# A change to a kernel

A Trainium2 kernel in Tile for eight cores. Each change is traced through the code before it is run; then its result is given, and at the end why.

## The inputs

From the reference program:

~~~python
kernel_name = 'mk_conv_attn_hybrid_d2_conv_nchw512_r2_e72106'
~~~

The reference program's inputs, by name, type and shape, before any split over the cores:

~~~text
x: bfloat16 [4, 256, 32, 32]
L0_conv_wq: bfloat16 [32, 256]
L0_conv_bq: bfloat16 [32]
L0_conv_wk: bfloat16 [32, 256]
L0_conv_bk: bfloat16 [32]
L0_conv_wv: bfloat16 [256, 256]
L0_conv_bv: bfloat16 [256]
L0_conv_gamma: bfloat16 [1]
L1_attn_W1: bfloat16 [256, 256]
L1_attn_W2: bfloat16 [256, 256]
L1_attn_bias: bfloat16 [256]
L1_ffn_expert_sel: bfloat16 [32, 256]
L1_ffn_keys: bfloat16 [32, 256, 64]
L1_ffn_values: bfloat16 [32, 64, 256]
~~~

## The kernel

This version passes the check below.

~~~python
import ml_dtypes
import numpy as np
import concourse.bass as bass
import concourse.tile as tile
from concourse import mybir
from concourse.libnrt import PhysicalAddress, get_dma_mask_from_physical, logical_to_physical_core_id
F32 = mybir.dt.float32
BF16 = mybir.dt.bfloat16
ACTF = mybir.ActivationFunctionType
ALU = mybir.AluOpType
AX = mybir.AxisListType
def input_shard_spec():
    return {"x": (("core_a", "core_b"), None, None, None)}
def _tables():
    t = np.zeros((128, 416), np.float32)
    t[:, 0:128] = np.eye(128)
    m = np.arange(128)[:, None]
    n = np.arange(128)[None, :]
    d = n - m
    t[:, 128:256] = np.where((d > 0) & (d <= 32), d, 0)
    i = np.arange(32)[:, None]
    j = np.arange(32)[None, :]
    prev = np.where(j <= i, 32 + j - i, 0)
    t[96:128, 256:288] = prev
    t[0, 288:416] = 1.0
    halo = np.zeros((2, 128, 32), np.float32)
    halo[1, 0:32, :] = prev
    return t.astype(ml_dtypes.bfloat16), halo.astype(ml_dtypes.bfloat16)
def _phys(arm, rank):
    return logical_to_physical_core_id(arm.logical - arm.logical % 8 + rank, arm.node_id_4, trn_type="TRN2")
def route(arm, rank):
    to = _phys(arm, 0)
    return PhysicalAddress.from_phys(to, node_id=arm.node_id_4), get_dma_mask_from_physical(_phys(arm, rank), to)
def inc_total(arm, ranks):
    return sum(route(arm, r)[1].bit_count() for r in ranks)
class Step:
    def __init__(self, alts, after=(), key=None, get=None, put=None, chain=True):
        self.alts, self.after, self.key, self.get, self.put, self.chain = alts, after, key, get, put, chain
def PE(dur, **kw):
    return Step([("PE", dur)], **kw)
def ACT(dur, **kw):
    return Step([("ACT", dur)], **kw)
def DVE(dur, **kw):
    return Step([("DVE", dur)], **kw)
def EVAC(cols, **kw):
    return Step([("ACT", cols / 1200 + 0.05), ("DVE", cols / 960 + 0.065)], **kw)
CROSS, SAME = 0.2, 0.13
class Lister:
    def __init__(self, times, slots):
        self.free = {"PE": 0.0, "ACT": 0.0, "DVE": 0.0}
        self.t = {k: (v, "DMA") for k, v in times.items()}
        self.pools = {k: [0.0] * n for k, n in slots.items()}
        self.heads = []
    def add(self, prio, gen):
        head = [prio, gen, None, None]
        self._next(head, first=True)
    def _next(self, head, eng=None, first=False):
        try:
            head[2] = next(head[1]) if first else head[1].send(eng)
        except StopIteration:
            if not first:
                self.heads.remove(head)
            return
        if first:
            self.heads.append(head)
    def _lat(self, end, src, eng):
        if src == "DMA":
            return end
        return end + (CROSS if src != eng else 0.0 if eng == "PE" else SAME)
    def _start(self, head, eng):
        st = head[2]
        t = 0.0
        if st.chain and head[3] is not None:
            t = self._lat(*head[3], eng)
        for k in st.after:
            if k not in self.t:
                return None
            t = max(t, self._lat(*self.t[k], eng))
        if st.get:
            if not self.pools[st.get]:
                return None
            t = max(t, min(self.pools[st.get]))
        return max(t, self.free[eng])
    def run(self):
        while self.heads:
            cand = []
            for h in self.heads:
                best = None
                for eng, dur in h[2].alts:
                    start = self._start(h, eng)
                    if start is not None and (best is None or start + dur < best[0] + best[2] - 1e-9):
                        best = (start, eng, dur)
                if best:
                    cand.append((best[0], best[1], best[2], h))
            assert cand, [(h[0], h[2].after, h[2].get) for h in self.heads]
            first = min(cand, key=lambda c: c[0])
            same = [c for c in cand if c[1] == first[1] and c[0] <= first[0] + 0.04]
            start, eng, dur, h = min(same, key=lambda c: (c[3][0], c[0]))
            st = h[2]
            if st.get:
                pool = self.pools[st.get]
                pool.remove(min(pool))
            end = start + dur
            self.free[eng] = end
            h[3] = (end, eng)
            if st.key is not None:
                self.t[st.key] = (end, eng)
            if st.put:
                self.pools[st.put].append(end + CROSS)
            self._next(h, eng)
        return max(self.free.values())
def kernel(tc, ins, outs):
    nc = tc.nc
    x = ins["x"]
    out = outs[0]
    ctab, htab = _tables()
    ctab_d = nc.inline_tensor(ctab, name="ctab")
    htab_d = nc.inline_tensor(htab, name="htab")
    half_pe = nc.tensor.partition_id() % 2
    with (
        tc.sbuf_pool(name="const", bufs=1) as cp,
        tc.sbuf_pool(name="work", bufs=4) as wp,
        tc.psum_pool(name="big", bufs=3) as pbig,
        tc.psum_pool(name="acc", bufs=3) as pacc,
        tc.psum_pool(name="sm", bufs=2) as psm,
    ):
        warm = cp.tile([128, 512], BF16, name="warm")
        nc.vector.memset(warm[:], 0.0)
        rows = cp.tile([128, 2, 256], BF16, name="rows")
        nc.vector.memset(rows[:], 0.0)
        eps = cp.tile([128, 1], F32, name="eps")
        nc.vector.memset(eps[:], 1e-5)
        lnh = cp.tile([128, 256], BF16, name="lnh")
        nc.vector.memset(lnh[:], 0.0)
        ident = cp.tile([128, 128], BF16, name="ident")
        nc.gpsimd.memset(ident[:], 1.0)
        nc.gpsimd.affine_select(
            out=ident[:], in_=ident[:], pattern=[[-1, 128]], compare_op=ALU.is_equal, fill=0.0, base=0,
            channel_multiplier=1,
        )
        x_sb = cp.tile([128, 2, 1024], BF16, name="x_sb")
        xf = x[0].rearrange("(k c) h w -> c k (h w)", k=2)
        wq = cp.tile([32, 256], BF16, name="wq")
        wk = cp.tile([32, 256], BF16, name="wk")
        nc.scalar.dma_start(out=wk[:], in_=ins["L0_conv_wk"][:, :])
        for k in range(2):
            nc.sync.dma_start(out=x_sb[:, k, :], in_=xf[:, k, :])
        nc.sync.dma_start(out=wq[:], in_=ins["L0_conv_wq"][:, :])
        bqk = cp.tile([128, 2], BF16, name="bqk")
        nc.gpsimd.dma_start(out=bqk[:, 1:2], in_=bass.AP(ins["L0_conv_bk"], 0, [[0, 4], [1, 32], [1, 1]]))
        nc.gpsimd.dma_start(out=bqk[:, 0:1], in_=bass.AP(ins["L0_conv_bq"], 0, [[0, 4], [1, 32], [1, 1]]))
        nc.scalar.preload_act_table_set("natural_log_exp_and_others")
        wv = cp.tile([128, 2, 256], BF16, name="wv")
        nc.sync.dma_start(out=wv[:], in_=ins["L0_conv_wv"][:, :].rearrange("(k o) c -> o k c", k=2))
        gam_b = cp.tile([128, 1], BF16, name="gam_b")
        nc.gpsimd.dma_start(out=gam_b[:], in_=bass.AP(ins["L0_conv_gamma"], 0, [[0, 128], [1, 1]]))
        nc.gpsimd.dma_start(out=rows[0:1, 0, :], in_=ins["L0_conv_bv"][:].unsqueeze(0))
        nc.gpsimd.dma_start(out=rows[0:1, 1, :], in_=ins["L1_attn_bias"][:].unsqueeze(0))
        mask = cp.tile([128, 4], F32, name="mask")
        nc.gpsimd.memset(mask[:], 1.0)
        nc.gpsimd.affine_select(
            out=mask[:], in_=mask[:], pattern=[[-32, 4]], compare_op=ALU.is_ge, fill=0.0, base=0, channel_multiplier=1
        )
        nc.gpsimd.affine_select(
            out=mask[:], in_=mask[:], pattern=[[32, 4]], compare_op=ALU.is_ge, fill=0.0, base=31, channel_multiplier=-1
        )
        ct = cp.tile([128, 416], BF16, name="ct")
        nc.sync.dma_start(out=ct[:], in_=ctab_d[:, :])
        half_sp = nc.sync.partition_id() % 2
        mh = cp.tile([128, 32], BF16, name="mh")
        nc.sync.dma_start(out=mh[:], in_=htab_d[bass.ds(half_sp, 1), :, :].rearrange("a p n -> p (a n)"))
        w1 = cp.tile([128, 2, 256], BF16, name="w1")
        nc.sync.dma_start(out=w1[:], in_=ins["L1_attn_W1"][:, :].rearrange("(k d) e -> d k e", k=2))
        w2 = cp.tile([128, 2, 256], BF16, name="w2")
        nc.sync.dma_start(out=w2[:], in_=ins["L1_attn_W2"][:, :].rearrange("(k d) e -> d k e", k=2))
        sel = cp.tile([32, 256], BF16, name="sel")
        nc.sync.dma_start(out=sel[:], in_=ins["L1_ffn_expert_sel"][:, :])
        keys = cp.tile([128, 2, 2048], BF16, name="keys")
        kv = ins["L1_ffn_keys"][:, :, :].rearrange("e (k d) h -> d k e h", k=2)
        for k in range(2):
            nc.sync.dma_start(out=keys[:, k, :].rearrange("d (e h) -> d e h", e=32), in_=kv[:, k, :, :])
        vals = cp.tile([128, 16, 256], BF16, name="vals")
        nc.sync.dma_start(
            out=vals[:],
            in_=ins["L1_ffn_values"][:, :, :].rearrange("e h v -> (e h) v").rearrange("(p j) v -> p j v", j=16),
        )
        IM = ct[:, 0:256]
        mprev = ct[:, 256:288]
        e0 = ct[:, 288:416]
        wkT = cp.tile([128, 2, 32], BF16, name="wkT")
        wqT = cp.tile([128, 2, 128], BF16, name="wqT")
        ksb = cp.tile([128, 32, 8], BF16, name="ksb")
        ksf = ksb[:].rearrange("p v k -> p (v k)")
        qa = cp.tile([128, 3, 128], BF16, name="qa")
        qb = cp.tile([128, 2, 128], BF16, name="qb")
        qcs = [cp.tile([128, 4, 128], BF16, name=f"qc{i}") for i in range(3)]
        for t in qcs:
            nc.gpsimd.memset(t[:], 0.0)
        qs = cp.tile([128, 384], BF16, name="qs")
        qw = [qa[:, i] for i in range(3)] + [qb[:, i] for i in range(2)] + [qcs[i // 4][:, i % 4] for i in range(12)]
        vT = [cp.tile([128, 2, 256], BF16, name=f"vT{g}") for g in range(4)]
        wvT = cp.tile([128, 2, 256], BF16, name="wvT")
        gam = cp.tile([128, 1], F32, name="gam")
        nc.gpsimd.tensor_copy(gam[:], gam_b[:])
        selT = cp.tile([128, 2, 32], BF16, name="selT")
        ln2T = [cp.tile([128, 2, 256], BF16, name=f"ln2T{i}") for i in range(2)]
        G = [cp.tile([128, 256], BF16, name=f"G{i}") for i in range(2)]
        every = cp.tile([128, 8, 2, 2, 256], BF16, name="every")
        ob = every[:, 0]
        sx = []
        for n in range(4):
            t = cp.tile([128, 38], F32, name=f"sx{n}")
            nc.gpsimd.memset(t[:, 32:38], 3.0)
            sx.append(t)
        lns = {-1: lnh}
        t2s = {}
        x4 = x_sb[:].rearrange("p k (h w) -> p k w h", h=32)
        xv = x_sb[:].rearrange("p k (m a) -> p k a m", a=8)
        keysj = keys[:].rearrange("d k (p j) -> d k j p", j=16)
        i32 = ident[0:32, 0:32]
        def mm(dst, lhsT, rhs, start, stop=False, **kw):
            nc.tensor.matmul(dst, lhsT=lhsT, rhs=rhs, start=start, stop=stop, skip_group_check=True, **kw)
        def copy(eng, dst, src):
            if eng == "ACT":
                nc.scalar.copy(dst, src)
            else:
                nc.vector.tensor_copy(dst, src)
        def prologue():
            pw = psm.tile([128, 512], F32, name="ps_warm", tag="sm")
            def warmup(n, reps):
                for _ in range(reps):
                    mm(pw[:, 0:n], warm[:, 0:128], warm[:, 0:n], True, True)
            yield PE(1.1, after=["warm"], get="sm")
            mm(pw[:, 0:256], warm[:, 0:128], warm[:, bass.ds(half_pe * 256, 256)], True, True)
            warmup(512, 2)
            warmup(128, 1)
            yield PE(0.06, after=["wk"], get="acc", key="wkp")
            pt = pacc.tile([128, 512], F32, name="ps_t", tag="acc")
            for k in range(2):
                mm(pt[:, k * 32 : k * 32 + 32], wk[:, k * 128 : k * 128 + 128], i32, k == 0, True)
            yield PE(0.45)
            warmup(128, 4)
            yield ACT(0.1, after=["wkp"], put="acc", key="wkT", chain=False)
            nc.scalar.copy(wkT[:].rearrange("p k o -> p (k o)"), pt[:, 0:64])
            yield PE(0.85, after=["x0", "wkT"], get="acc")
            pk = pacc.tile([128, 512], F32, name="ps_k", tag="acc")
            for k in range(2):
                if k == 1:
                    yield PE(0.85, after=["x1"], key="kp", put="sm")
                for j in range(4):
                    mm(
                        pk[32 * j : 32 * j + 32, 0:256], wkT[:, k, :], x_sb[:, k, 256 * j : 256 * j + 256],
                        k == 0, k == 1, tile_position=(0, 32 * j),
                    )
            yield PE(0.25, after=["wq"], get="sm", key="tq")
            pt = psm.tile([128, 512], F32, name="ps_tq", tag="sm")
            for k in range(2):
                kc = slice(k * 128, k * 128 + 128)
                mm(pt[:, k * 128 : k * 128 + 128], wq[:, kc], i32.unsqueeze(1).to_broadcast([32, 4, 32]), k == 0, True)
            yield DVE(0.39, after=["kp"], key="ksb", put="acc", chain=False)
            nc.vector.tensor_scalar(
                ksb[:].rearrange("p v k -> p k v"), pk[:, 0:256].rearrange("p (k v) -> p k v", k=8),
                bqk[:, 1:2], None, ALU.add,
            )
            yield ACT(0.27, put="sm", key="wqT", after=["tq"], chain=False)
            nc.scalar.copy(wqT[:].rearrange("p k o -> p (k o)"), pt[:, 0:256])
            yield PE(0.18, get="acc", key="qp0")
            pq = [pacc.tile([128, 512], F32, name="ps_q", tag="acc")]
            qparts = [
                (0, slice(0, 32), lambda k: x4[:, k, 15, :], True),
                (0, slice(32, 160), lambda k: x4[:, k, bass.ds(half_pe * 16, 4), :], False),
                (1, slice(0, 384), lambda k: x4[:, k, bass.ds(half_pe * 16 + 4, 12), :], True),
            ]
            for q, sl, rhs, first in qparts:
                if q == 1:
                    yield PE(0.4, get="acc", key="qp1")
                    pq.append(pacc.tile([128, 512], F32, name="ps_q", tag="acc"))
                for k in range(2):
                    mm(pq[q][:, sl], wqT[:, k, :], rhs(k), k == 0 and first, k == 1)
            def spread(dst, src, nw):
                nc.vector.scalar_tensor_tensor(
                    dst.rearrange("p w (h j) -> p (w h) j", j=4), src.unsqueeze(2).to_broadcast([128, nw * 32, 4]),
                    bqk[:, 0:1], mask[:].unsqueeze(1).to_broadcast([128, nw * 32, 4]), ALU.add, ALU.mult,
                )
            yield DVE(0.53, after=["qp0"], key="qa", chain=False)
            spread(qa[:], pq[0][:, 0:96], 3)
            yield DVE(0.4, after=["qp0"], key="qb", put="acc", chain=False)
            spread(qb[:], pq[0][:, 96:160], 2)
            yield ACT(0.46, after=["qp1"], key="qs", put="acc", chain=False)
            nc.scalar.activation(qs[:], pq[1][:, 0:384], ACTF.Identity, bias=bqk[:, 0:1])
            for i in range(3):
                for j in range(4):
                    sl = slice(32 * j, 32 * j + 32)
                    nc.gpsimd.tensor_copy(
                        qcs[i][sl].rearrange("p w (h j) -> p (w h) j", j=4)[:, :, j], qs[sl, i * 128 : i * 128 + 128]
                    )
                t = sched.t["qs"][0] + 0.3 + 0.8 * (i + 1)
                sched.t[f"qc{i}"] = (t, "POOL")
        def vproj():
            yield PE(0.3, after=["wv", "tq"], get="sm")
            ps = psm.tile([128, 512], F32, name="ps_wv", tag="sm")
            psv = ps[:].rearrange("p (k o) -> p k o", k=2)
            for k in range(2):
                for o in range(2):
                    mm(psv[:, k, o * 128 : o * 128 + 128], wv[:, o, k * 128 : k * 128 + 128], ident[:],
                       k == 0 and o == 0, True)
            eng = yield EVAC(512, put="sm", key="wvT")
            copy(eng, wvT[:], psv)
            for g in range(4):
                for a in range(2):
                    yield PE(0.36, after=["wvT", "ct", "qp1"], get="sm" if a == 0 else None, chain=False, key=("vp", g))
                    if a == 0:
                        ps = psm.tile([128, 512], F32, name="ps_v", tag="sm")
                    dst = ps[:, a * 256 : a * 256 + 256]
                    for k in range(2):
                        mm(dst, xv[:, k, 2 * g + a, :], wvT[:, k, :], k == 0 and a == 0)
                    mm(dst, e0, rows[:, 0, :], False, True)
                eng = yield EVAC(512, put="sm", key=("v", g))
                psv = ps[:].rearrange("p (a c) -> p a c", a=2)
                if eng == "ACT":
                    nc.scalar.activation(vT[g][:], psv, ACTF.Copy, scale=gam[:])
                else:
                    nc.vector.tensor_scalar(vT[g][:], psv, gam[:], None, ALU.mult)
            yield PE(0.1, after=["sel"], get="sm")
            ps = psm.tile([128, 512], F32, name="ps_sel", tag="sm")
            for k in range(2):
                mm(ps[:, k * 32 : k * 32 + 32], sel[:, k * 128 : k * 128 + 128], i32, k == 0, True)
            eng = yield EVAC(64, put="sm", key="sel_t")
            copy(eng, selT[:], ps[:, 0:64].rearrange("p (k o) -> p k o", k=2))
        def normalize(dst, t, np_, tag, key, put=None):
            yield DVE(0.331)
            st = wp.tile([128, 6], F32, name="st" + tag)
            nc.vector.bn_stats(st[:np_], t)
            yield DVE(0.075)
            mv = wp.tile([128, 2], F32, name="mv" + tag)
            nc.vector.bn_aggr(mv[:np_], st[:np_])
            nm = wp.tile([128, 1], F32, name="nm" + tag)
            nc.gpsimd.tensor_scalar(nm[:np_], mv[:np_, 0:1], -1.0, None, ALU.mult)
            yield ACT(0.188)
            lv = wp.tile([128, 1], F32, name="lv" + tag)
            nc.scalar.activation(lv[:np_], mv[:np_, 1:2], ACTF.Ln, bias=eps[:np_])
            yield ACT(0.094)
            rs = wp.tile([128, 1], F32, name="rs" + tag)
            nc.scalar.activation(rs[:np_], lv[:np_], ACTF.Exp, scale=-0.5)
            eng = yield Step([("DVE", 0.452), ("ACT", 0.77)], key=key, put=put)
            if eng == "DVE":
                nc.vector.tensor_scalar(dst, t, mv[:np_, 0:1], rs[:np_], ALU.subtract, ALU.mult)
            else:
                nb = wp.tile([128, 1], F32, name="nb" + tag)
                nc.scalar.activation(nb[:np_], nm[:np_], ACTF.Copy, scale=rs[:np_])
                nc.scalar.activation(dst, t, ACTF.Identity, scale=rs[:np_], bias=nb[:np_])
        def halo(Ah):
            yield PE(1.2, after=[("v", g) for g in range(4)] + [("A", 0)], get="sm")
            T = psm.tile([128, 512], F32, name="Th", tag="sm")
            for k in range(2):
                mm(T[0:32, k * 128 : k * 128 + 128], x_sb[:, k, 480:512], ident[:], k == 0)
            for k8 in range(8):
                mm(T[0:32, 0:256], Ah[:, 0, :, k8], vT[k8 // 2][:, k8 % 2, :], False, k8 == 7)
            yield from normalize(lnh[0:32, :], T[0:32, 0:256], 32, "h", ("ln", -1), put="sm")
        def chunk(n):
            w0 = 1 + 4 * n
            banks = []
            if n == 0:
                banks = [(0, [0], "qa"), (1, [1, 2], "qa"), (3, [3, 4], "qb")]
            else:
                banks = [(0, [w0, w0 + 1], f"qc{n - 1}"), (2, [w0 + 2, w0 + 3], f"qc{n - 1}")]
            nt = 5 if n == 0 else 4
            o = nt - 4
            nb = len(banks)
            E = [None] * nb
            negm = wp.tile([128, 5, 8], BF16, name="negm")
            P = wp.tile([128, 5, 32, 8], BF16, name="P")
            def bank(b, i0, ws, q):
                m = len(ws)
                yield PE(m * 0.131, after=[q, "ksb"], get="big", key=("E", n, b))
                Eb = pbig.tile([128, 512], F32, name="E", tag="big")
                E[b] = Eb
                for i, w in enumerate(ws):
                    mm(Eb[:, i * 256 : i * 256 + 256], qw[w], ksf, i == 0)
                yield DVE(m * 0.267 + 0.065)
                nc.vector.tensor_reduce(
                    negm[:, i0 : i0 + m, :], Eb[:, : m * 256].rearrange("p (w v k) -> p w k v", w=m, v=32),
                    AX.X, ALU.max, negate=True,
                )
                yield PE(m * 0.131)
                mm(
                    Eb[:, : m * 256], ident[:], negm[:, i0 : i0 + m, :].unsqueeze(2).to_broadcast([128, m, 32, 8]),
                    False, True,
                )
                yield ACT(m * 0.213 + 0.05, key=("p", n, b), put="big" if b < nb - 1 else None)
                nc.scalar.activation(
                    P[:, i0 : i0 + m].rearrange("p w v k -> p (w v k)"), Eb[:, : m * 256], ACTF.Exp
                )
            for b, (i0, ws, q) in enumerate(banks):
                spawn(1 + n, bank(b, i0, ws, q))
            yield PE(0.25, after=[("E", n, nb - 1)], get="acc")
            T2 = pacc.tile([128, 512], F32, name="T", tag="acc")
            T = T2[:, 0:256]
            for k in range(2):
                mm(
                    T[:, k * 128 : k * 128 + 128], x_sb[:, k, bass.ds(half_pe * 512 + n * 128, 128)], ident[:], k == 0
                )
            yield PE(0.55, after=[("p", n, b) for b in range(nb)], chain=False)
            S = E[-1]
            for v in range(32):
                mm(S[:, : nt * 8], ident[:], P[:, :nt, v, :], v == 0, v == 31)
            yield DVE(0.265, put="big")
            R = wp.tile([128, 5, 8], BF16, name="R")
            with nc.allow_low_precision("bf16 probabilities"):
                nc.vector.reciprocal(R[:, :nt].rearrange("p w k -> p (w k)"), S[:, : nt * 8])
            yield DVE(0.6, key=("A", n))
            A5 = wp.tile([128, 5, 32, 8], BF16, name="A")
            nc.vector.tensor_tensor(
                A5[:, :nt], P[:, :nt], R[:, :nt].unsqueeze(2).to_broadcast([128, nt, 32, 8]), ALU.mult
            )
            if n == 0:
                spawn(0.5, halo(A5))
            A = A5[:, o : o + 4]
            yield PE(1.05, after=[("v", g) for g in range(4)])
            for k8 in range(8):
                mm(T, A[:, :, :, k8], vT[k8 // 2][:, k8 % 2, :], False)
            ln = wp.tile([128, 256], BF16, name="ln")
            yield from normalize(ln[:], T, 128, "a", ("ln", n))
            lns[n] = ln
            yield PE(0.27, get="sm")
            U = psm.tile([128, 512], F32, name="U", tag="sm")
            Uv = U[:].rearrange("p (k s n) -> p k s n", k=2, s=2)
            for k in range(2):
                mm(U[:, k * 256 : k * 256 + 256], ln[:, k * 128 : k * 128 + 128], IM, k == 0)
            yield PE(0.05, after=[("ln", n - 1)])
            for k in range(2):
                mm(Uv[:, k, 1, 0:32], lns[n - 1][:, k * 128 : k * 128 + 128], mh[:] if n == 0 else mprev, False, True)
            eng = yield EVAC(512, put="sm")
            lt = wp.tile([128, 2, 2, 128], BF16, name="lt")
            copy(eng, lt[:].rearrange("p k s n -> p (k s n)"), U[:])
            yield PE(0.66)
            mm(T, e0, rows[:, 1, :], False)
            for k in range(2):
                mm(T, lt[:, k, 0, :], w1[:, k, :], False)
                mm(T, lt[:, k, 1, :], w2[:, k, :], False, k == 1)
            ln2 = wp.tile([128, 256], BF16, name="ln2")
            yield from normalize(ln2[:], T, 128, "b", ("ln2", n))
            yield PE(0.13, get="sm", key=("xp", n))
            X = psm.tile([128, 512], F32, name="X", tag="sm")
            for k in range(2):
                mm(X[:, k * 128 : k * 128 + 128], ln2[:, k * 128 : k * 128 + 128], ident[:], k == 0, True)
            eng = yield EVAC(256, put="acc", key=("t2", n), after=[("ln2", n)], chain=False)
            t2 = wp.tile([128, 256], BF16, name="t2")
            copy(eng, t2[:], T)
            t2s[n] = t2
            sl = slice((n % 2) * 128, (n % 2) * 128 + 128)
            eng = yield EVAC(256, put="sm", key=("x", n), after=[("xp", n)], chain=False)
            copy(eng, ln2T[n // 2][:, :, sl], X[:, 0:256].rearrange("p (k n) -> p k n", k=2))
            yield PE(0.05, get="sm", after=["sel_t"])
            L = psm.tile([128, 512], F32, name="L", tag="sm")
            for k in range(2):
                mm(L[:, 0:32], ln2T[n // 2][:, k, sl], selT[:, k, :], k == 0, k == 1)
            yield ACT(0.08, put="sm")
            sg = wp.tile([128, 32], F32, name="sg")
            nc.scalar.activation(sg[:], L[:, 0:32], ACTF.Exp, scale=-1.0)
            yield DVE(0.085)
            nc.vector.tensor_scalar(sg[:], sg[:], 1.0, None, ALU.add)
            yield DVE(0.27)
            sc = sx[n]
            nc.vector.reciprocal(sc[:, 0:32], sg[:])
            yield DVE(0.108)
            m8 = wp.tile([128, 8], F32, name="m8")
            nc.vector.max(m8[:], sc[:])
            yield DVE(0.108)
            r = wp.tile([128, 38], F32, name="r")
            nc.vector.match_replace(r[:], m8[:], sc[:], 0.0)
            yield DVE(0.2)
            gw = wp.tile([128, 32, 4], BF16, name="gw")
            nc.vector.tensor_tensor(
                gw[:], sc[:, 0:32].unsqueeze(2).to_broadcast([128, 32, 4]),
                r[:, 0:32].unsqueeze(2).to_broadcast([128, 32, 4]), ALU.subtract,
            )
            yield PE(0.07, get="sm")
            Gp = psm.tile([128, 512], F32, name="Gp", tag="sm")
            mm(Gp[:, 0:128], gw[:].rearrange("p e a -> p (e a)"), ident[:], True, True)
            eng = yield EVAC(128, put="sm", key=("g", n))
            copy(eng, G[n // 2][:, sl], Gp[:, 0:128])
        Hs, hrs, hgs, Os = {}, {}, {}, {}
        def moe_keys(n):
            sl = slice((n % 2) * 128, (n % 2) * 128 + 128)
            for jj in range(4):
                yield PE(0.53, after=[("x", n), "keys"], get="big", key=("H", n, jj), chain=False)
                H = pbig.tile([128, 4, 128], F32, name="H", tag="big")
                for a in range(4):
                    for k in range(2):
                        mm(H[:, a, :], keysj[:, k, jj * 4 + a, :], ln2T[n // 2][:, k, sl], k == 0 and a == 0, k == 1)
                Hs[n, jj] = H
        def moe_relu(n):
            for jj in range(4):
                yield ACT(0.478, after=[("H", n, jj)], key=("hr", n, jj), put="big", chain=False)
                hr = wp.tile([128, 4, 128], BF16, name="hr", bufs=16)
                nc.scalar.activation(hr[:], Hs[n, jj][:], ACTF.Relu)
                hrs[n, jj] = hr
        def moe_gate(n):
            sl = slice((n % 2) * 128, (n % 2) * 128 + 128)
            for jj in range(4):
                yield DVE(0.335, after=[("hr", n, jj), ("g", n)], key=("hg", n, jj), chain=False)
                hg = wp.tile([128, 4, 128], BF16, name="hg", bufs=16)
                nc.vector.tensor_tensor(
                    hg[:], hrs[n, jj][:], G[n // 2][:, sl].unsqueeze(1).to_broadcast([128, 4, 128]), ALU.mult
                )
                hgs[n, jj] = hg
        def moe_values(n, cs):
            hf, first = n // 2, n % 2 == 0
            sl = slice((n % 2) * 128, (n % 2) * 128 + 128)
            okey = (hf, cs[0])
            yield PE(
                0.066 * len(cs), after=[("t2", n), ("hg", n, 0), "vals"] + ([] if first else [("o", okey)]),
                get="acc" if first else None, key=("o", okey) if first else None,
            )
            if first:
                Os[okey] = pacc.tile([128, 2, 256], F32, name="O", tag="acc")
            O = Os[okey]
            for i, c in enumerate(cs):
                mm(O[:, i, sl], t2s[n][:, c * 128 : c * 128 + 128], ident[:], first and i == 0)
            for jj in range(4):
                yield PE(
                    0.265 * len(cs), after=[("hg", n, jj)], key=("ov", n, cs[0]) if jj == 3 else None
                )
                for i, c in enumerate(cs):
                    for a in range(4):
                        mm(O[:, i, sl], vals[:, jj * 4 + a, c * 128 : c * 128 + 128], hgs[n, jj][:, a, :],
                           False, jj == 3 and a == 3)
            if not first:
                eng = yield EVAC(256 * len(cs), put="acc", after=[("ov", n - 1, cs[0])])
                copy(eng, ob[:, hf, cs[0] : cs[-1] + 1], O[:, 0 : len(cs), :])
        times = dict(warm=10.4, wk=11.0, x0=11.9, x1=12.6, wq=12.7, wv=13.4, ct=13.9, sel=15.3, keys=21.6, vals=24.6)
        sched = Lister(times, dict(big=3, acc=3, sm=2))
        spawn = sched.add
        with tc.manual_schedule(engines={mybir.EngineType.PE, mybir.EngineType.Activation, mybir.EngineType.DVE}):
            spawn(0, prologue())
            spawn(0.7, vproj())
            for n in range(4):
                spawn(1 + n, chunk(n))
            for n in range(4):
                spawn(5 + n, moe_keys(n))
                spawn(0.9 + n, moe_relu(n))
                spawn(4.5 + n, moe_gate(n))
                if n < 2:
                    spawn(6 + n, moe_values(n, [0, 1]))
                else:
                    spawn(6 + n, moe_values(n, [0]))
                    spawn(7 + n, moe_values(n, [1]))
            sched.run()
        of = out.rearrange("b (c p) h w -> p b c (h w)", c=2)
        ET = mybir.EngineType
        pieces = [(0, 0, 2), (1, 0, 1), (1, 1, 1)]
        with tc.collective(replica_groups=[list(range(8))], shared_outs=[every[:, 1:8]], sems=6) as cc:
            for arm in tc.SwitchCoreId([ET.Pool, ET.SP], n=256):
                rank = arm.logical % 8
                if rank == 0:
                    cc.wait_entry_barrier(synchronizes=[every[:, 1:8]])
                    for i, (hf, c0, nch) in enumerate(pieces):
                        cs = slice(c0, c0 + nch)
                        def store(b0, b1):
                            for c in range(c0, c0 + nch):
                                for q in range(2):
                                    n0 = q * 512 + hf * 256
                                    nc.sync.dma_start(
                                        out=of[:, b0:b1, c, n0 : n0 + 256],
                                        in_=every[:, 2 * b0 + q : 2 * b1 : 2, hf, c, :],
                                    )
                        cc.wait_inc(cc.sems[2 * i], inc_total(arm, (1, 2, 3)), acquire=[every[:, 1:4, hf, cs]])
                        store(0, 2)
                        cc.wait_inc(cc.sems[2 * i + 1], inc_total(arm, (4, 5, 6, 7)), acquire=[every[:, 4:8, hf, cs]])
                        store(2, 4)
                else:
                    dst, mask_ = route(arm, rank)
                    for i, (hf, c0, nch) in enumerate(pieces):
                        cs = slice(c0, c0 + nch)
                        cc.remote_dma(
                            every[:, rank, hf, cs], ob[:, hf, cs],
                            remote_sem=cc.sems[2 * i + rank // 4], pid=dst.pnc, routing_id=dst.rid, dma_engine_mask=mask_,
                        )
~~~

## The check

Each version is built for the chip and then run in the instruction-level simulator with its race detector on. The run must end, and the outputs must be finite and agree with the reference within bounds. A version can fail by a data race, a semaphore race, a deadlock, NaN or inf, wrong values, a read of memory that it has not written, or a refusal by the build. The simulator fills memory that was never written with NaN and refuses most reads of bytes that still belong to an earlier tile. Tile gives a tile its slot at its first write; tiles of one tag take their slots in the order in which the code first writes them, while other ready work may be reordered; a deadlock over slots is found when the kernel is built.

## Change 1, to the kernel above

~~~diff
--- before.py
+++ after.py
@@ -226,14 +226,15 @@
             else:
                 nc.vector.tensor_copy(dst, src)
         def prologue():
-            pw = psm.tile([128, 512], F32, name="ps_warm", tag="sm")
+            pw = pbig.tile([128, 512], F32, name="ps_warm", tag="big")
             def warmup(n, reps):
                 for _ in range(reps):
                     mm(pw[:, 0:n], warm[:, 0:128], warm[:, 0:n], True, True)
-            yield PE(1.1, after=["warm"], get="sm")
+            yield PE(2.2, after=["warm"], get="big")
+            warmup(512, 3)
             mm(pw[:, 0:256], warm[:, 0:128], warm[:, bass.ds(half_pe * 256, 256)], True, True)
-            warmup(512, 2)
-            warmup(128, 1)
+            warmup(512, 1)
+            warmup(128, 4)
             yield PE(0.06, after=["wk"], get="acc", key="wkp")
             pt = pacc.tile([128, 512], F32, name="ps_t", tag="acc")
             for k in range(2):
@@ -242,11 +243,11 @@
             warmup(128, 4)
             yield ACT(0.1, after=["wkp"], put="acc", key="wkT", chain=False)
             nc.scalar.copy(wkT[:].rearrange("p k o -> p (k o)"), pt[:, 0:64])
-            yield PE(0.85, after=["x0", "wkT"], get="acc")
+            yield PE(0.43, after=["x0", "wkT"], get="acc")
             pk = pacc.tile([128, 512], F32, name="ps_k", tag="acc")
             for k in range(2):
                 if k == 1:
-                    yield PE(0.85, after=["x1"], key="kp", put="sm")
+                    yield PE(0.43, after=["x1"], key="kp")
                 for j in range(4):
                     mm(
                         pk[32 * j : 32 * j + 32, 0:256], wkT[:, k, :], x_sb[:, k, 256 * j : 256 * j + 256],
@@ -262,6 +263,8 @@
                 ksb[:].rearrange("p v k -> p k v"), pk[:, 0:256].rearrange("p (k v) -> p k v", k=8),
                 bqk[:, 1:2], None, ALU.add,
             )
+            yield PE(0.25, put="big")
+            warmup(128, 4)
             yield ACT(0.27, put="sm", key="wqT", after=["tq"], chain=False)
             nc.scalar.copy(wqT[:].rearrange("p k o -> p (k o)"), pt[:, 0:256])
             yield PE(0.18, get="acc", key="qp0")
@@ -529,7 +532,7 @@
             if not first:
                 eng = yield EVAC(256 * len(cs), put="acc", after=[("ov", n - 1, cs[0])])
                 copy(eng, ob[:, hf, cs[0] : cs[-1] + 1], O[:, 0 : len(cs), :])
-        times = dict(warm=10.4, wk=11.0, x0=11.9, x1=12.6, wq=12.7, wv=13.4, ct=13.9, sel=15.3, keys=21.6, vals=24.6)
+        times = dict(warm=9.28, wk=11.0, x0=11.9, x1=12.6, wq=12.7, wv=13.4, ct=13.9, sel=15.3, keys=21.6, vals=24.6)
         sched = Lister(times, dict(big=3, acc=3, sm=2))
         spawn = sched.add
         with tc.manual_schedule(engines={mybir.EngineType.PE, mybir.EngineType.Activation, mybir.EngineType.DVE}):
~~~

### Trace

1. The diff, hunk by hunk.
 - `pw` moves from `psm` tag `sm` (2 banks) to `pbig` tag `big` (3 banks). Its step gets `"big"` and lasts 2.2. Warm-up becomes 3×512, one 256 with the `half_pe` offset, 1×512, 4×128.
 - The two key-projection steps drop from 0.85 to 0.43. The `x1` step loses `put="sm"`.
 - A new PE step with `put="big"` and `warmup(128, 4)` stands between the `ksb` add and the `wqT` copy.
 - `times["warm"]` goes from 10.4 to 9.28. No semaphore, SBUF tile or DMA changes.

2. Legality of the moved tile. `[128, 512]` F32 is 2048 bytes per partition, one bank. `big` already holds `E` tiles of that shape and `H` tiles of 4·128 fp32, also 2048 bytes. The pools remain 3+3+2 = 8 banks, so nothing grows. Each matmul output is at most 512 fp32 columns, which fits the one-bank limit in the Trainium skill's PSUM page. This closes.

3. Operands of the warm-up. `warm` is written by `nc.vector.memset(warm[:], 0.0)` over all 512 columns before the schedule. `bass.ds(half_pe * 256, 256)` reads 0..255 or 256..511, both inside. The instruction using the register now comes fourth rather than first. `half_pe` is made at the top of `kernel`, before any of them, so the order does not matter to its value. All bytes read were written.

4. Does any consumer see the warm-up results? `pw` is written only by `mm` with start and stop True, and no line reads it. The number of repetitions cannot enter an output. Later tiles in its bank begin with `start` True: `E` uses `i == 0`, `H` uses `k == 0 and a == 0`. Each such start clears the written-bits of the bank over all 128 output partitions, so old bits from `pw` do not turn an overwrite into an addition. Wrong values from this source are excluded.

5. Is the bank of `pw` handed over while it is still written? The accesses to `pw` are the opening block, the `warmup(128, 4)` after `yield PE(0.45)`, and the new `warmup(128, 4)`. `run` applies the step's put and then calls `_next`, which emits the body before another head is chosen. So the last write is emitted in the same turn as the put. Any later `get="big"` emits behind it. Both `pw` and the first write of `E` or `H` are TensorE, and the Trainium skill states that matmuls start and complete in program order. Tile also tracks the release. No other engine touches `pw`, so it cannot collide with a reader.

6. The `big` count. It starts at 3; `pw` takes one, leaving 2. The put returns it to 3. The next getters are the chunk 0 banks, `after=[q, "ksb"]` with q equal to `qa` or `qb`. `qa` comes from a prologue step later than the put step, since the generator runs in order: put, `wqT`, `qp0`, possibly `qp1`, then `qa`. Thus no `E` can be requested while `pw` holds its slot. `moe_keys` waits on `("x", n)`, later still. Chunk 0 then takes all three slots exactly as before, and bank 0 returns one after its exponential. The last bank returns its slot after `R`.

7. The `sm` count after the move. Before, `pw` held one and `ps_tq` the other until `kp` returned the first. Now `ps_tq` takes one of two and `ps_wv` may take the other at once. Is there a missing put? `pw` no longer gets `sm`, and the put at `x1` is gone, so the pair is removed together. `ps_tq` returns its slot with `wqT`; `ps_wv` returns its own at the evacuation. The third `sm` getter is `ps_v` for g=0, `after=["wvT", "ct", "qp1"]`; `qp1` is scheduled after the `wqT` step, which emitted the read of `ps_tq`. A duplicate or lost slot does not arise.

8. Can the new PE step block the prologue? It chains on the `ksb` DVE step, whose predecessors are `kp` and the `acc` slot. With rough numbers: the opener runs 9.28 to 11.48, the `wk` step follows, the key steps start around 12 and 12.6, `ksb` ends near 13.7, and the new step ends near 14.2. It requires no slot. `wqT` has `chain=False` and depends on `tq`, so it is not tied to the warm-up in the model, and on ACT the real copy reads only `ps_tq`. No cycle.

9. Neighbours of the new PE work. In emission order PE has the `tq` matmuls, possibly `ps_wv` matmuls, the four warm-ups, then `qp0`. They target `sm`, `big` and `acc` banks, all different live tiles. The K=32 matmuls (`wk`, `tq`) and K=128 warm-ups write different banks, so the row-tile rule of the Trainium skill's PSUM page is not touched.

10. `acc` through the prologue: `ps_t` takes one and `wkT` returns it, `ps_k` takes one and `ksb` returns it, then two `ps_q`. The `acc` gets and puts of these lines are unchanged, and the shorter durations alter modelled starts.

11. Shifted times may reorder the heads. Could two `U` tiles occupy `sm` while `halo` still needs one, with `U` for n=0 waiting on `("ln", -1)`? `halo` becomes ready once `A` of chunk 0 and all `v` are done, with priority 0.5. `U` for n=0 must first wait on the same conditions plus eight value matmuls and a whole normalisation, and `U` for n=1 on another chain from the next queries. Shifts of under a microsecond early on leave that gap. `lns[n - 1]` is looked up only after the `("ln", n - 1)` key exists, so no lookup fails.

12. Late pools under a shift. Chunk 3's `T` waits on an `acc` slot returned by `t2` of chunk 0, while the first `O` also needs `hg` of chunk 0, which comes after the gate chain. Even if that `O` came first, chunk 1's `t2` would give `T` its slot. `H` slots return by the ReLU, which depends on `H` alone; `hr` and `hg` have 16 buffers for 16 uses. Data waits are Tile's, since `times` feeds only the lister, so an optimistic 9.28 cannot release a read early.

13. Weighing: no step ends in a fault. The riskiest new access is the first `E` write into the bank `pw` used, closed by the `put="big"` step, emitted ahead of `qa`, and by PE program order. Remaining doubt is a slot cycle from a reordered list, which the traced dependencies speak against. The forecast is that the version passes.

Verdict before the run: it passes the check (chance of passing: 93 in 100).

### Result

The version passed the check.

## Why change 1 passed

A near version deadlocked:

~~~text
concourse.bass_interp.DeadlockException: Deadlock detected!
Tile ps_wv_234 (needed by I-235, InstMatmult from kernel.py::222) is waiting for a slot of tag 'sm' of pool 'sm' (bufs=2); all of that tag's slots are held by ps_tq_230, ps_warm_195.
If the tiles on a line above must be live at the same time, raise bufs= for their tag or give some of them another tag.
Core 0, ins I-236, InstMatmult from kernel.py::222 deadlocked waiting for instruction I-235, InstMatmult from kernel.py::222 to start in instruction I-236
Core 0, ins I-237, InstMatmult from kernel.py::222 deadlocked waiting for instruction I-235, InstMatmult from kernel.py::222 to start in instruction I-237
[cut]
~~~

From that version to this one:

~~~diff
--- before.py
+++ after.py
@@ -227,9 +227,9 @@
                 nc.vector.tensor_copy(dst, src)
         def prologue():
-            pw = psm.tile([128, 512], F32, name="ps_warm", tag="sm")
+            pw = pbig.tile([128, 512], F32, name="ps_warm", tag="big")
             def warmup(n, reps):
                 for _ in range(reps):
                     mm(pw[:, 0:n], warm[:, 0:128], warm[:, 0:n], True, True)
-            yield PE(1.1, after=["warm"], get="sm")
+            yield PE(2.2, after=["warm"], get="big")
             warmup(512, 3)
             mm(pw[:, 0:256], warm[:, 0:128], warm[:, bass.ds(half_pe * 256, 256)], True, True)
@@ -244,9 +244,9 @@
             yield ACT(0.1, after=["wkp"], put="acc", key="wkT", chain=False)
             nc.scalar.copy(wkT[:].rearrange("p k o -> p (k o)"), pt[:, 0:64])
-            yield PE(0.85, after=["x0", "wkT"], get="acc")
+            yield PE(0.43, after=["x0", "wkT"], get="acc")
             pk = pacc.tile([128, 512], F32, name="ps_k", tag="acc")
             for k in range(2):
                 if k == 1:
-                    yield PE(0.85, after=["x1"], key="kp", put="sm")
+                    yield PE(0.43, after=["x1"], key="kp")
                 for j in range(4):
                     mm(
@@ -264,5 +264,5 @@
                 bqk[:, 1:2], None, ALU.add,
             )
-            yield PE(0.25)
+            yield PE(0.25, put="big")
             warmup(128, 4)
             yield ACT(0.27, put="sm", key="wqT", after=["tq"], chain=False)
@@ -533,5 +533,5 @@
                 eng = yield EVAC(256 * len(cs), put="acc", after=[("ov", n - 1, cs[0])])
                 copy(eng, ob[:, hf, cs[0] : cs[-1] + 1], O[:, 0 : len(cs), :])
-        times = dict(warm=10.4, wk=11.0, x0=11.9, x1=12.6, wq=12.7, wv=13.4, ct=13.9, sel=15.3, keys=21.6, vals=24.6)
+        times = dict(warm=9.28, wk=11.0, x0=11.9, x1=12.6, wq=12.7, wv=13.4, ct=13.9, sel=15.3, keys=21.6, vals=24.6)
         sched = Lister(times, dict(big=3, acc=3, sm=2))
         spawn = sched.add
~~~

The change could most easily have broken at the point where the lister's account of a bank and Tile's real tile lifetime part. `pw` is written in three blocks of the prologue, the last in the new `warmup(128, 4)` after the `ksb` add, so its bank is live until then.

In the near version `pw` still had `tag="sm"`, its slot was given back in the model at `yield PE(0.85, after=["x1"], key="kp", put="sm")`, and the later block stood behind a bare `yield PE(0.25)`. Once `ps_tq` had its slot, the lister believed the other of the two `sm` slots free and could list `ps_wv` before that last block. Tile held both: the message names `ps_tq_230` and `ps_warm_195` as holders and `ps_wv_234` as the tile that waits. Only PE writes `pw`, and its slot was still held when I-235 came up, so its remaining writes stood behind I-235 on the PE queue and the slot was never released. `ps_tq` gives its slot back only with the `wqT` copy, which the generator lists after that last block. By the lister's durations the copy out of `ps_wv` goes ahead of it on ACT and holds it up; that link is inferred, since the cut message does not show it.

Here `pw` is a `big` tile, the early put is gone, and `yield PE(0.25, put="big")` returns the slot in the same turn that emits the last write. The first other `big` tile is an `E`, whose step waits for `qa`, a key set later in the same generator. `sm` is left to `ps_tq` and `ps_wv`. The rule, a slot released only after a tile's last access, comes from the message and the code.

On a chip. No chip run of this version is shown, and a pass in the simulator leaves that open.

The trace in hindsight. The forecast was right, by the right cause. Steps 5 to 7 decided it: last write of `pw` emitted with its put, `E` after `qa`, and `sm` freed of `pw`. Step 7 says "the pair is removed together", and the near version kept that pair, with its `put="sm"` ahead of a later write.

Step 8 is loose: "the key steps start around 12 and 12.6" and "`ksb` ends near 13.7" agree with 12.6 + 0.43 + 0.2 + 0.39 = 13.62, but the new step then ends at 13.62 + 0.2 + 0.25 = 14.07, not near 14.2. Step 8 is false in naming the `acc` slot as a predecessor of `ksb`: that step waits on `kp` alone and returns an `acc` slot. It also passes over that `wqT`, though its start is not chained, is listed only after the warm-up step. Step 7 has the old order wrong: the `kp` step with its put is listed before `ps_tq` gets a slot. In step 6 `qp1` is not a possibility, since its step always precedes `qa`. None of these changes the verdict. Steps 11 and 12 rested on an estimate of the reordered list rather than a full run of it; the pass settles that doubt for the build.

To carry over. When a hand-made list counts slots and a change adds a later write to a tile, check that the modelled put stands at the tile's last access, not at an earlier one, and that the tag has a slot left for whatever may be listed in between.
